# A change to a kernel

A Trainium2 kernel in raw Bass. Each change is traced through the code before it is run; then its result is given, and at the end why.

## The inputs

From the reference program:

~~~python
kernel_name = 'mk_perceiver_d2_seqx_r2_e4c3b0'
~~~

The reference program's inputs, by name, type and shape:

~~~text
x: float32 [1, 512, 512]
ctx_1024: float32 [1, 8192, 512]
mask_BxS2_bk0: bool [1, 8192]
mask_Bx1xSxS2_ik1: int32 [1, 1, 512, 8192]
L0_xattn_Wq: float32 [512, 512]
L0_xattn_bq: float32 [512]
L0_xattn_Wkv: float32 [1024, 512]
L0_xattn_bkv: float32 [1024]
L0_xattn_qn_w: float32 [32]
L0_xattn_qn_b: float32 [32]
L0_xattn_kn_w: float32 [32]
L0_xattn_kn_b: float32 [32]
L0_xattn_Wo: float32 [512, 512]
L0_xattn_bo: float32 [512]
L0_attn_w_qkv: float32 [512, 1536]
L0_attn_b_qkv: float32 [1536]
L0_attn_w_out: float32 [512, 512]
L0_attn_b_out: float32 [512]
L0_ffn_router: float32 [512, 8]
L0_ffn_W1: float32 [8, 512, 2048]
L0_ffn_W2: float32 [8, 2048, 512]
L1_xattn_Wq: float32 [512, 512]
L1_xattn_bq: float32 [512]
L1_xattn_Wk: float32 [512, 512]
L1_xattn_bk: float32 [512]
L1_xattn_Wv: float32 [512, 512]
L1_xattn_bv: float32 [512]
L1_xattn_Wo: float32 [512, 512]
L1_xattn_bo: float32 [512]
L1_attn_cantor_coords: float32 [1024]
L1_attn_Wq: float32 [512, 512]
L1_attn_Wk: float32 [512, 512]
L1_attn_Wv: float32 [512, 512]
L1_attn_Wo: float32 [512, 512]
L1_attn_bo: float32 [512]
L1_ffn_Wg: float32 [512, 8]
L1_ffn_W1: float32 [8, 512, 1024]
L1_ffn_W2: float32 [8, 1024, 512]
~~~

## The kernel

This version passes the check below. Parts that the changes do not touch are left out, as marked.

~~~python
import numpy as np
import concourse.bass as bass
from concourse import mybir
F32 = mybir.dt.float32
F32R = mybir.dt.float32r
BF16 = mybir.dt.bfloat16
I32 = mybir.dt.int32
U8 = mybir.dt.uint8
U32 = mybir.dt.uint32
ALU = mybir.AluOpType
ACT = mybir.ActivationFunctionType
AX = mybir.AxisListType
S, D, H, HD = 512, 512, 16, 32
SK, KT, NT = 8192, 128, 64
CHT = 4
# ... lines 16 to 23 left out
        self.sem, self.name, self.to = nc.alloc_semaphore(name), name, to
class Queue:
    def __init__(self, name):
        self.name, self.items, self.stack = name, [], []
    def __call__(self, fn, tok=None, n=1):
        self.items.append(("op", fn, tok, n))
    def take(self, tok, n=1):
        assert tok.to == self.name, (tok.name, tok.to, self.name)
        self.items.append(("take", tok, n))
# ... lines 33 to 35 left out
    def give(self, tok, n=1):
        self.items.append(("give", tok, n))
    def load(self, reg, src, lo, hi):
        self.items.append(("load", reg, src, lo, hi))
    def begin(self, kind, *what):
        self.stack.append((self.items, kind, what))
        self.items = []
    def end(self):
        body = self.items
        self.items, kind, what = self.stack.pop()
# ... lines 46 to 48 left out
    def _run(self, e, items, R):
        for it in items:
            if it[0] == "op":
                ins = it[1](e, R)
                if it[2] is not None:
# ... lines 54 to 60 left out
            elif it[0] == "load":
# ... lines 62 to 69 left out
def constants():
    p = np.arange(128)
    f = np.float32
    parts = {}
    parts["ident"] = np.eye(128, dtype=f)
    parts["identb"] = parts["ident"]
    c = np.arange(128)
    bs = np.zeros((128, 4, 128), f)
    bk = np.zeros((128, 4, 128), f)
# ... lines 79 to 88 stand in the diff
        og[:, g, 8 * g:8 * g + 8] = 1
    parts["og"] = og.reshape(128, 128)
    parts["up"] = (p[:, None] < c[None]).astype(f)
    parts["upb"] = parts["up"]
    parts["onesb"] = np.ones((128, 128), f)
    parts["tri"] = np.broadcast_to((np.arange(8)[:, None] > np.arange(8)[None]).astype(f).reshape(1, 64), (128, 64))
    parts["e8"] = np.broadcast_to(np.arange(8, dtype=f) * 8, (128, 8))
    parts["e4"] = np.broadcast_to(np.arange(8, dtype=f) * 4, (128, 8))
    parts["thr"] = np.broadcast_to(np.array(NV[:-1], f), (128, len(NV) - 1))
    parts["iota"] = np.broadcast_to(np.arange(72, dtype=f), (128, 72))
    parts["tm"] = (p[:, None] - NT).astype(f)
    parts["cq"] = np.where(c[None] < p[:, None], f(-BIG), f(0))
    parts["ck"] = np.where(p[:, None] < c[None], f(-BIG), f(0))
    r = np.arange(384)[None] - 128 - p[:, None]
    parts["bandq"] = np.where((r >= -32) & (r <= 31), f(0), f(-BIG))
    parts["bandk"] = np.where((r >= -31) & (r <= 32), f(0), f(-BIG))
    parts["z12"] = np.zeros((128, 12), f)
    parts["one"] = np.ones((128, 1), f)
    parts["e5"] = np.full((128, 1), 1e-5, f)
    parts["e6"] = np.full((128, 1), 1e-6, f)
    off, at = {}, 0
    for k, v in parts.items():
        off[k] = (at, v.shape[1])
        at += v.shape[1]
    return np.concatenate(list(parts.values()), 1), off
def build(nc, a, out, stop=99, dbg=None):
    q = {n: Queue(n) for n in ("pe", "act", "dve", "pool", "sp")}
    pe, act, dve, pool, sp = (q[n] for n in ("pe", "act", "dve", "pool", "sp"))
    toks = {}
    def T(name, to):
        if name not in toks:
            toks[name] = Tok(nc, name, to)
        assert toks[name].to == to, name
        return toks[name]
    base = (nc.sbuf_base + 31) // 32 * 32
    def sb(name, shape, dt, at):
        size = int(np.prod(shape[1:])) * {F32: 4, F32R: 4, I32: 4, BF16: 2, U8: 1}[dt]
        assert at % 32 == 0 and base + at + size <= nc.sbuf_usable_end, (name, at, size)
        return nc.alloc_sbuf_tensor_at(name, shape, dt, offset=base + at)
# ... lines 128 to 134 stand in the diff
    QST, KST, VT, RAW, CH, CL = 0, 32768, 65536, 73728, 81920, 90112
    PP, RR, AO, WK, WV, HL = 98304, 114688, 122880, 131072, 147456, 163840
    KC, SQ, STD, RSH, CON = 176128, 184320, 192512, 194560, 196608
    qst = sb("qst", [128, H, 512], F32R, QST)
    kst = sb("kst", [128, H, 512], F32R, KST)
    vt = sb("vt", [128, CHT, 512], F32, VT)
    raw = sb("raw", [128, CHT, 4, KT], F32, RAW)
    ch = sb("ch", [128, CHT, 4, KT], F32R, CH)
    cl = sb("cl", [128, CHT, 4, KT], F32R, CL)
# ... lines 144 to 146 left out
    wkh = sb("wkh", [128, 4, 512], F32R, WK)
    wkl = sb("wkl", [128, 4, 512], F32R, WK + 8192)
    wvh = sb("wvh", [128, 4, 512], F32R, WV)
    wvl = sb("wvl", [128, 4, 512], F32R, WV + 8192)
    hl = sb("hl", [128, 2, 3, 512], F32R, HL)
    kc = sb("kc", [128, 4, 512], F32, KC)
    sq = sb("sq", [128, 4, 512], F32, SQ)
    std = sb("std", [128, 512], F32, STD)
    rsl = sb("rsl", [128, 512], F32R, STD)
    rsh = sb("rsh", [128, 512], F32R, RSH)
# ... lines 157 to 169 left out
    chr_ = sb("chr", [128, 4, 512], F32, CH)
    wr1 = sb("wr1", [128, 4, 512], F32, KST)
    wr2 = sb("wr2", [128, 4, 512], F32, KST + 8192)
    rawf = raw[:].rearrange("p k c t -> p k (c t)")
    C = {}
    at = CON
    for k, dt in KEEP.items():
        C[k] = sb("c_" + k, [128, COFF[k][1]], dt, at)
# ... lines 178 to 180 left out
    def sm(name, n, dt=F32, parts=128):
        nonlocal at
        if name not in small:
            small[name] = sb(name, [parts, n], dt, at)
            at += (n * 4 + 31) // 32 * 32
        return small[name]
    mrow = nc.dram_tensor("mrow", (67, KT), F32).ap()
    ends = nc.dram_tensor("ends_in", (2, S), F32).ap()
    fr = {b: T("fr%d" % b, "pe") for b in range(8)}
    def load(dst, src, tok):
        sp(lambda e, R: e.dma_start(dst, src), tok, 16)
    load(cst[:], a["consts"], T("ld_c", "dve"))
    m32 = sm("m32", 32, I32)[0:NT, :]
    m8 = m32.bitcast(U8)
    load(m32, a["mask0"], T("ld_m", "dve"))
    bcol = sm("bcol", 32)
    load(bcol[:, 0:28], a["cols0"], T("ld_b", "dve"))
    bcol1 = sm("bcol1", 12)
    load(bcol1[:], a["cols1"], T("ld_b", "dve"))
    load(xs[:], a["x"], T("ld_x", "dve"))
    load(wk0[:], a["L0_xattn_WkT"], T("ld_k0", "dve"))
    load(wq0[:], a["L0_xattn_WqT"], T("ld_q0", "dve"))
    dve.take(T("ld_c", "dve"), 16)
    for k in KEEP:
        o, w = COFF[k]
        dve(lambda e, R, k=k, o=o, w=w: e.tensor_copy(C[k][:], cst[:, o:o + w]), T("con", "dve"))
    dve.take(T("con", "dve"), len(KEEP))
    for t in fr.values():
# ... lines 209 to 213 left out
    lst = sm("lst", NLIST + 4, I32)
    some = sm("some", 1)
    dchain = T("dchain", "dve")
    def chain(fn, tok=dchain):
# ... lines 218 to 223 stand in the diff
        chain(lambda e, R: e.tensor_scalar(neg[0:NT, :], keep, 1.0, BIG, ALU.subtract, ALU.mult), T("neg", "sp"))
        sp.take(T("neg", "sp"))
        sp(lambda e, R: e.dma_start(mrow[0:NT, :], neg[0:NT, :]), T("mrow", "sp"), 16)
# ... lines 227 to 230 left out
        pe(lambda e, R: e.matmul(ps[0:NT, 7, 0:1], C["up"][0:NT, 0:NT], act64, start=True, stop=True), T("pe_dve", "dve"))
        dve.take(T("pe_dve", "dve"))
        chain(lambda e, R: e.tensor_copy(rank[0:NT, :], ps[0:NT, 7, 0:1]))
        chain(lambda e, R: e.tensor_scalar(o64[0:NT, :], C["iota"][0:NT, 0:NLIST], rank[0:NT, :], act64, ALU.is_equal, ALU.mult),
              T("dve_pe", "pe"))
        pe.take(T("dve_pe", "pe"))
        pe(lambda e, R: e.matmul(ps[0:1, 7, 0:NLIST], C["tm"][0:NT, :], o64[0:NT, :], start=True, stop=True))
        pe(lambda e, R: e.matmul(ps[0:1, 7, 128:128 + NLIST], C["one"][0:NT, :], o64[0:NT, :], start=True, stop=True), T("pe_dve", "dve"))
# ... lines 239 to 244 left out
        dve(lambda e, R: e.tensor_scalar(lst[0:1, NLIST:NLIST + 1], occ[0:1, 0:1], 1.0, 1.0, ALU.max, ALU.subtract), dchain)
# ... lines 246 to 249 left out
    def load_all(reg, src, hi):
        for n in ("pe", "act", "dve", "pool", "sp"):
            q[n].take(T("l_n_" + n, n))
            q[n].load(reg, lambda R: src, 0, hi)
# ... lines 254 to 256 left out
    keep0, act0 = sm("keep0", 128), sm("act0", 1)
# ... lines 258 to 260 left out
    load(mrow[NT:NT + 3, :], a["mrows"], T("mrow2", "sp"))
    load(ends, a["ends"], T("mrow2", "sp"))
    sp.take(T("mrow2", "sp"), 32)
    make_list(keep0[0:NT, :], act0[0:NT, :])
    eps5, eps6 = C["e5"], C["e6"]
    def flat(w):
        return w[:].rearrange("p k c t -> p k (c t)")
    def split(src, hi, lo, ready, n, tok):
        if ready is not None:
            act.take(ready, n)
        act(lambda e, R: e.activation(hi, src, ACT.Copy), T("w_hi", "dve"))
        dve.take(T("w_hi", "dve"))
        dve(lambda e, R: e.tensor_tensor(lo, src, hi.bitcast(F32), ALU.subtract), tok)
# ... lines 274 to 279 left out
    def layernorm(x, y, yh, yl, banks):
        st, mv, sd, rs = sm("ln_st", 24), sm("ln_mv", 8), sm("ln_sd", 4), sm("ln_rs", 4)
# ... lines 282 to 293 left out
        for t in range(4):
# ... lines 295 to 302 left out
            act(lambda e, R, t=t, v=v: e.activation(yh[:, :, 128 * t:128 * t + 128], v, ACT.Copy), T("ln_rdy", "pe") if yl is None else T("ln_h", "dve"))
            if yl is not None:
                dve.take(T("ln_h", "dve"))
                dve(lambda e, R, t=t, v=v: e.tensor_tensor(yl[:, :, 128 * t:128 * t + 128], v, yh[:, :, 128 * t:128 * t + 128].bitcast(F32), ALU.subtract),
# ... lines 307 to 311 left out
    def product(o, wh, wl, xh, xl, tok, part=None):
        n = len(wh)
        ops = [(c, k) for c in range(n) for k in range(3)]
        half = len(ops) // 2
        for c, k in ops if part is None else ops[part * half:(part + 1) * half]:
            w, x = ((wh[c], xh[c]), (wl[c], xh[c]), (wh[c], xl[c]))[k]
            first, last = (c, k) == ops[0], (c, k) == ops[-1]
            pe(lambda e, R, w=w, x=x, first=first, last=last: e.matmul(o, w, x, start=first, stop=last), tok if last else None)
    class Heads:
        def __init__(self, wh, wl, xh, xl, bias, norm, dst, is_q, mask=False):
            self.wh, self.wl, self.xh, self.xl, self.bias, self.norm, self.dst, self.mask = wh, wl, xh, xl, bias, norm, dst, mask
            self.dup, self.lo = (1, 2) if is_q else (2, 1)
            self.gate = None if is_q else T("kq_free", "sp")
            self.done = T("qst_rdy" if is_q else "kst_rdy", "pe")
        def project(self, g, b, part=None):
            if part in (None, 0):
                pe.take(fr[b])
            product(ps[:, b, :], [self.wh[:, c, 128 * g:128 * g + 128] for c in range(4)], [self.wl[:, c, 128 * g:128 * g + 128] for c in range(4)],
                    self.xh, self.xl, T("hp_ps", "act"), part)
            if part == 0:
                return
            bias = self.bias[:, g:g + 1]
            act.take(T("hp_ps", "act"))
            if self.norm:
                if g == 0:
                    act.take(T("kc_free", "act"))
                act(lambda e, R: e.activation(sq[:, g, :], ps[:, b, :], ACT.Square, bias=bias), T("hp_sq", "pe"))
                act(lambda e, R: e.activation(kc[:, g, :], ps[:, b, :], ACT.Identity, bias=bias), fr[b])
            else:
                s = g % 2
# ... lines 342 to 392 stand in the diff
                sp.give(T("kc_free", "act"))
            if self.gate:
                sp.take(self.gate)
            for j in range(4):
                sp(lambda e, R, j=j: e.dma_start(self.dst[0:96, 4 * g + j, :].bitcast(F32), hl[32 * j:32 * j + 32, s, :, :].bitcast(F32)), d, 16)
            if self.mask:
# ... lines 399 to 407 stand in the diff
    xctx = a["ctxT"]
    mk1 = kst[104:105, 0, :]
    def idx(i, k):
        return lambda R: lst[0:1, bass.ds(i(R) * CHT + k, 1)]
    def load_chunk(i):
        sp.take(T("raw_free", "sp"))
        for k in range(CHT):
            sp.load("c%d" % k, idx(i, k), 0, NT)
# ... lines 416 to 421 stand in the diff
        sp.take(T("mk", "sp"), 16 * CHT)
    def split_chunk(k):
# ... lines 424 to 431 stand in the diff
        pe.take(T("c_rdy", "pe"))
        pe.give(T("raw_free", "sp"))
    def values(k, b, part=None):
        if part in (None, 0):
            pe.take(fr[b])
        product(ps[:, b, :], [ch[:, k, c, :] for c in range(4)], [cl[:, k, c, :] for c in range(4)],
                [wvh[:, c, :] for c in range(4)], [wvl[:, c, :] for c in range(4)], T("v_ps", "act"), part)
    def values_out(k, b):
        act.take(T("v_ps", "act"))
        act.take(T("vt_free", "act"))
        act(lambda e, R: e.activation(vt[:, k, :], ps[:, b, :], ACT.Copy), fr[b])
    def largest(rows):
        mx = sm("mx", 64)
# ... lines 445 to 458 left out
    def shift_rows(row):
        mx = sm("mx", 64)
# ... lines 461 to 463 left out
        for t in range(4):
            pe(lambda e, R, t=t: e.transpose(ps[0:H, 4, 128 * t:128 * t + 128], mx[:, 16 * t:16 * t + 16], C["ident"][:]),
               T("mx_t", "act") if t == 3 else None)
        act.take(T("mx_t", "act"))
        act(lambda e, R: e.activation(mh[0:H, :], ps[0:H, 4, :], ACT.Copy, scale=-1.0), T("mx_h", "dve"))
        dve.take(T("mx_h", "dve"))
        chain(lambda e, R: e.scalar_tensor_tensor(out=ml[0:H, :], in0=ps[0:H, 4, :], scalar=-1.0, in1=mh[0:H, :].bitcast(F32),
                                                  op0=ALU.mult, op1=ALU.subtract))
# ... lines 472 to 475 left out
        sp(lambda e, R: e.dma_start(qst[row + 1:row + 2, :, :].bitcast(F32), ml[0:H, :].bitcast(F32)), T("sh", "sp"), 16)
        sp.take(T("sh", "sp"), 32)
        sp.give(T("sh_rdy", "pe"))
# ... lines 479 to 485 stand in the diff
            if t == 0 and u == 0:
                pe.take(T("kst_rdy", "pe"))
# ... lines 488 to 490 left out
            pe(lambda e, R: e.matmul(ps[:, u, :], kst[0:99, h, KT * t:KT * t + KT], qst[0:99, h, :], start=True, stop=mask is None),
               T("qk", "act") if mask is None else None)
            if mask is not None:
                pe(lambda e, R: e.matmul(ps[:, u, :], C["identb"][:], mask[:, t, :], start=False, stop=True), T("qk", "act"))
# ... lines 495 to 497 left out
            if t != 3:
                act.take(T("pa_free", "act"))
            act(lambda e, R: e.activation(pp[:, 4 * (s % 2) + u, :], ps[:, u, :], ACT.Exp, scale=SCALE), fr[u])
        def pv(s):
# ... lines 502 to 504 left out
            for j in range(4):
                tok = T("s_ps", "dve") if t == 3 else T("vt_free", "act") if g == 3 else None
                pe(lambda e, R, j=j: e.matmul(ps[32 * j:32 * j + 32, 4 + g % 2, :], vt[:, t, 128 * g + 32 * j:128 * g + 32 * j + 32],
                                              pp[:, 4 * (s % 2) + j, :], start=(t == 0), stop=(t == 3), skip_group_check=True), tok if j == 3 else None)
        def adds(s):
# ... lines 510 to 512 left out
            for u in range(4):
                x = pp[:, 4 * (s % 2) + u, :]
                dve.take(T("p_rdy", "dve"))
                if t == 1:
                    y = pp[:, 4 * (1 - s % 2) + u, :]
# ... lines 518 to 526 stand in the diff
            dve.take(T("s_ps", "dve"))
# ... lines 528 to 546 stand in the diff
        pv(15)
        for u in range(4):
# ... lines 549 to 555 stand in the diff
            pe(lambda e, R, j=j: e.matmul(ps[32 * j:32 * j + 32, 6, :], C["og"][:, 32 * g:32 * g + 32], rr[:, j, :], start=False, stop=False,
                                          skip_group_check=True), T("rr_free", "dve") if j == 3 else None)
    sm_mh, sm_ml = (sb(n, [H, 512], F32R, HL + o) for n, o in (("mh", 0), ("ml", 2048)))
    zb = sm("zb", 256)[:].bitcast(BF16)
    bcc = sm("bcc", 8)
# ... lines 561 to 566 left out
    for k in range(4):
        pool(lambda e, R, k=k: e.dma_start(xrows[1024 + 64 * k:1088 + 64 * k, :].rearrange("p (b n) -> (p b) n", b=2), zb.bitcast(F32)), T("zr", "pool"), 16)
    def xattn(L):
# ... lines 570 to 575 stand in the diff
            dve.give(T("kq_free", "sp"), 4)
            dve.give(T("vt_free", "act"), 4)
            dve.take(T("ld_b", "dve"), 32)
# ... lines 579 to 583 left out
            chain(lambda e, R: e.tensor_tensor(bcc[:], bcol[:, 0:8], ps[:, 7, 0:8], ALU.subtract))
# ... lines 585 to 587 left out
            bias, bv = bcc, bcol[:, 8:12]
            qn, kn = (bcol[:, 12:13], bcol[:, 13:14]), (bcol[:, 14:15], bcol[:, 15:16])
        else:
            sp.take(T("xs_rdy", "sp"))
            sp(lambda e, R: e.dma_start(xsave, xs[:].rearrange("p t n -> p (t n)")), T("xsave", "sp"), 16)
            for w, n, d in ((wq0, "q", "act"), (wk0, "k", "act")):
                load(w[:], a[p + "W%sT" % n], T("ld_%s1" % n, d))
            sp.take(T("xsave", "sp"), 16)
# ... lines 596 to 601 stand in the diff
        load(wv0[:], a[p + "WvT"], T("ld_w", "act"))
        for w, ld, h, l, n in ((wq0, "ld_q0", wqh, wql, "wq_rdy"), (wk0, "ld_k0", wkh, wkl, "wk_rdy")):
            if L == 0:
                dve.take(T(ld, "dve"), 16)
                center_weight(w[:])
                dve.give(T("dve_act", "act"))
                split(w[:], h[:], l[:], T("dve_act", "act"), 1, T(n, "pe"))
            else:
# ... lines 610 to 615 stand in the diff
        if L == 0:
            sp.take(T("x_free", "sp"))
        row_of(qst[96:97], 66, 1)
        sp.take(T("q1", "sp"), 16)
        hq = Heads(wqh, wql, [yth[:, c, :] for c in range(4)], [ytl[:, c, :] for c in range(4)], bias[:, 0:4], qn, qst, True)
        hk = chunk_heads(bias[:, 4:8], kn)
# ... lines 622 to 627 stand in the diff
            hq.variance(4)
        pe.take(T("wv_rdy", "pe"))
        chunk_taken()
        values(0, 7)
        values_out(0, 7)
        values(1, 4)
        values_out(1, 4)
# ... lines 635 to 658 stand in the diff
        pe.take(T("qst_rdy", "pe"), 4)
        pe.take(T("kst_rdy", "pe"), 4)
        largest(97)
# ... lines 662 to 671 left out
        pe.take(T("sh_rdy", "pe"))
        pe.give(T("kst_rdy", "pe"), 4)
        for n in q:
# ... lines 675 to 713 stand in the diff
        general(L, hk, kn)
        dve.give(T("x_free", "sp"))
        sp.take(T("kq_free", "sp"), 4)
        sp.give(T("kq_free", "sp"), 4)
        load(wr1[:], a["L%d_attn_Wk" % L], T("ld_wk", "act"))
        load(wr2[:], a["L%d_attn_Wv" % L], T("ld_wv", "act"))
        sp.take(T("x_free", "sp"))
        load(xs[:].rearrange("p t n -> p (t n)"), a["x"].rearrange("p t n -> p (t n)") if L == 0 else xsave, T("ld_xb", "dve"))
        load(bo[:], a[p + "bo"].broadcast_to([128, 512]), T("ld_xb", "dve"))
        finish(bv, wkh, wkl, 2)
        pe.give(T("raw_free", "sp"))
    cnt, uni = sm("cnt", 64), sm("uni", 1)
# ... lines 726 to 746 left out
    def seen_keys():
        kt, k64, a64, u = sm("kt", 64), sm("keep0", 128), sm("act0", 1), sm("un", 64)
# ... lines 749 to 767 left out
        dve(lambda e, R: e.tensor_tensor(rsl[:], std[:], rsh[:].bitcast(F32), ALU.subtract), T("hp_rs", "pe"))
    mneg = sb("mneg", [128, CHT, 512], BF16, CL)
    rawi = sb("rawi", [128, CHT, 512], I32, RAW)
    bad = sm("bad", 1, I32)
    def judge(L):
        okc = sm("okc", 2)
        chain(lambda e, R: e.tensor_scalar(sq[:, 0, :], ps[:, 6, :], 1e25, None, ALU.is_le, ALU.add, accum_out=okc[:, 0:1]))
        if L == 1:
            chain(lambda e, R: e.tensor_tensor(okc[:, 0:1], okc[:, 0:1], uni[:], ALU.mult))
# ... lines 777 to 779 left out
        pe(lambda e, R: e.matmul(ps[0:1, 7, 0:1], okc[:, 0:1], C["one"][:], start=True, stop=True), T("pe_dve", "dve"))
        invert_sums()
        dve.take(T("pe_dve", "dve"))
        chain(lambda e, R: e.tensor_tensor(okc[0:1, 1:2], some[0:1, :], ps[0:1, 7, 0:1], ALU.mult))
# ... lines 784 to 787 left out
    def general(L, hk, kn):
# ... lines 789 to 791 left out
        pe.take(T("hp_rs", "pe"))
        pe.take(T("wo_rdy", "pe"))
        pe.take(T("wq_rdy", "pe"))
        pe.give(T("raw_free", "sp"))
        sp.take(T("raw_free", "sp"))
        load(rawf, a[p + "WkT"], T("g_w", "dve"))
        load(chr_[:], a[p + "WvT"], T("ld_w", "act"))
        dve.take(T("g_w", "dve"), 16)
        if L == 0:
            center_weight(rawf)
        dve.give(T("dve_act", "act"))
        split(rawf, wkh[:], wkl[:], T("dve_act", "act"), 1, T("wk_rdy", "pe"))
        split(chr_[:], wvh[:], wvl[:], T("ld_w", "act"), 16, T("wv_rdy", "pe"))
        pe.take(T("wk_rdy", "pe"))
        pe.take(T("wv_rdy", "pe"))
        pe.give(T("raw_free", "sp"))
        if L == 1:
            dve(lambda e, R: e.tensor_copy(lst[0:1, 0:NT], C["iota"][0:1, 0:NT]), dchain)
            dve(lambda e, R: e.memset(lst[0:1, NLIST + 1:NLIST + 2], NT // CHT), dchain)
            dve.take(dchain, 2)
            sp(lambda e, R: e.dma_start(mrow[0:NT, :], mrow[NT + 1:NT + 2, :].broadcast_to([NT, KT])), T("mrow", "sp"), 16)
# ... lines 813 to 818 stand in the diff
        def chunk(with_values):
            load_chunk(lambda R: R["i"])
# ... lines 821 to 834 stand in the diff
                    values_out(k, (7, 4)[k % 2])
            for b in (4, 7):
                pe.take(fr[b])
                pe.give(fr[b])
            pe.give(T("raw_free", "sp"))
            if L == 1:
                sp.take(T("raw_free", "sp"))
                sp(lambda e, R: e.dma_start(rawi[:], a["mkeys"][bass.ds(R["i"] * CHT, CHT)].rearrange("k p n -> p k n")), T("g_w", "dve"), 16)
                dve.take(T("g_w", "dve"), 16)
                dve(lambda e, R: e.tensor_scalar(mneg[:], rawi[:], 1, -BIG, ALU.is_equal, ALU.mult), T("dve_pe", "pe"))
                pe.take(T("dve_pe", "pe"))
                pe.give(T("raw_free", "sp"))
# ... lines 847 to 850 left out
        for h in range(H):
            for t in range(4):
                b = t
                pe.take(fr[b])
                pe(lambda e, R, h=h, t=t, b=b: e.matmul(ps[:, b, :], qst[0:97, h, 128 * t:128 * t + 128], kst[0:97, h, :], start=True, stop=L == 0,
                                                                   skip_group_check=L == 1),
                   T("mx_ps", "dve") if L == 0 else None)
                if L == 1:
                    for k in range(CHT):
                        pe(lambda e, R, k=k, t=t, b=b: e.matmul(ps[:, b, KT * k:KT * k + KT], mneg[:, k, 128 * t:128 * t + 128], C["identb"][:],
                                                                start=False, stop=True, skip_group_check=True), T("mx_ps", "dve") if k == CHT - 1 else None)
# ... lines 862 to 871 left out
        if L == 1:
# ... lines 873 to 878 left out
            for h in range(H):
                dve(lambda e, R, h=h: e.tensor_tensor(qst[0:96, h, :], qst[0:96, h, :].bitcast(F32), al_[0:96, :], ALU.mult), dchain)
# ... lines 881 to 888 left out
            dve.begin("if", lambda R: R["ng"] == 0)
            chain(lambda e, R: e.memset(ao[:], float("nan")))
            dve.end()
# ... lines 892 to 898 stand in the diff
        dve.take(T("rr_free", "dve"))
        invert_sums()
        sp.take(T("raw_free", "sp"))
        load(rawf, a[p + "WoT"], T("ld_w", "act"))
        load(chr_[:], a["L%d_attn_Wq" % L], T("ld_wq", "act"))
        split(rawf, wkh[:], wkl[:], T("ld_w", "act"), 16, T("wo_rdy", "pe"))
        split(chr_[:], wvh[:], wvl[:], T("ld_wq", "act"), 16, T("wq_rdy", "pe"))
        for n in q:
            q[n].end()
    def finish(bv, woh, wol, loads):
        ah, al = ([w[:, g].rearrange("p c t -> p (c t)") for g in range(4)] for w in (ch, cl))
        pe.take(T("hp_rs", "pe"))
        for g in range(4):
            b = g
            pe.take(fr[b])
            pe(lambda e, R, g=g, b=b: e.matmul(ps[:, b, :], C["bs"][:, 128 * g:128 * g + 128], rsh[:], start=True, stop=False))
            pe(lambda e, R, g=g, b=b: e.matmul(ps[:, b, :], C["bs"][:, 128 * g:128 * g + 128], rsl[:], start=False, stop=True), T("hp_rb", "dve"))
            dve.take(T("hp_rb", "dve"))
            t = sq[:, g, :]
            chain(lambda e, R, g=g, b=b, t=t: e.tensor_tensor(t, ao[:, g, :], ps[:, b, :], ALU.mult))
# ... lines 919 to 921 left out
            act(lambda e, R, g=g, t=t: e.activation(ah[g], t, ACT.Identity, bias=bv[:, g:g + 1]), T("at_h", "dve"))
            dve.take(T("at_h", "dve"))
            dve(lambda e, R, g=g, t=t: e.scalar_tensor_tensor(out=al[g], in0=t, scalar=bv[:, g:g + 1], in1=ah[g].bitcast(F32), op0=ALU.add, op1=ALU.subtract),
# ... lines 925 to 929 left out
        pe.take(T("wo_rdy", "pe"))
# ... lines 931 to 939 left out
    def sattn(L):
        yh, yl = ([w[:, c, :] for c in range(4)] for w in (yth1, ytl1))
        layernorm(xs, y1, yth1, ytl1, (4, 5, 6, 7))
        if L == 0:
            bias = bcol[:, 16:28]
            keys_of = lambda t: (128 * t, 512 - 128 * t)
            queries_of = lambda t: (0, 128 * t + 128)
            out_q = lambda t, w: (0, 128, C["cq"][:])
            out_k = lambda t, w: (w - 128, 128, C["ck"][:])
            order, ns = (3, 2, 1, 0), 96
        else:
            bias = C["z12"][:]
            keys_of = queries_of = lambda t: (min(max(128 * t - 64, 0), 256), 256)
            band = lambda n: lambda t, w: (0, 256, C[n][:, 128 + keys_of(t)[0] - 128 * t:384 + keys_of(t)[0] - 128 * t])
# ... lines 954 to 956 left out
        pe.take(T("wq_rdy", "pe"))
        hq = Heads(wvh, wvl, yh, yl, bias[:, 0:4], None, qst, True)
        hk = Heads(wkh, wkl, yh, yl, bias[:, 4:8], None, kst, False)
# ... lines 960 to 966 stand in the diff
        pe.give(T("kst_ok", "sp"))
        sp.take(T("raw_free", "sp"))
        load(rawf, a["L%d_attn_Wo" % L], T("ld_w", "act"))
        sp.take(T("kst_ok", "sp"))
        row_of(kst[ns:ns + 2], 66, 2)
        if L == 1:
            often = std[0:2, :]
            load(often, a["often"], T("ld_of", "act"))
            split(often, rsh[0:2, :], rsl[0:2, :], T("ld_of", "act"), 16, T("of_rdy", "pe"))
# ... lines 976 to 978 left out
            for k in range(2):
                for n, w in ((0, rsh), (1, rsl)):
# ... lines 981 to 985 left out
        for t in range(4):
            b = (7, 4, 7, 4)[t]
            pe.take(fr[b])
            product(ps[:, b, :], [x[:, 128 * t:128 * t + 128] for x in yh], [x[:, 128 * t:128 * t + 128] for x in yl],
# ... lines 990 to 997 stand in the diff
        pe.take(T("kst_rdy", "pe"), 4)
        mx = sm("mx", 64)
        v = mx[:].rearrange("p (t h) -> p h t", h=H)
        n = 0
        for h in range(H):
            for t in range(4):
# ... lines 1004 to 1008 left out
                pe(lambda e, R, h=h, t=t, b=b, k0=k0, w=w: e.matmul(ps[:, b, 0:w], qst[0:ns, h, 128 * t:128 * t + 128], kst[0:ns, h, k0:k0 + w],
                                                                   start=True, stop=False, skip_group_check=True))
                pe(lambda e, R, b=b, o=o, ow=ow, m=m: e.matmul(ps[:, b, o:o + ow], C["identb"][:], m, start=False, stop=True, skip_group_check=True),
# ... lines 1012 to 1024 left out
        def pv(s):
# ... lines 1026 to 1028 left out
            first, last = s % 4 == 0, s % 4 == 3
            if first:
                pe.take(fr[b])
                if L == 1:
                    pe(lambda e, R: e.matmul(ps[:, b, :], zb[:, 0:128], zb, start=True, stop=False, skip_group_check=True))
            for j in range(4):
                pe(lambda e, R, j=j: e.matmul(ps[32 * j:32 * j + 32, b, q0:q0 + w], vt[:, t, 128 * g + 32 * j:128 * g + 32 * j + 32],
                                              pp[:, 4 * (s % 2) + j, 0:w], start=first and L == 0, stop=last, skip_group_check=True))
            for j in range(4):
                pe(lambda e, R, j=j: e.matmul(ps[32 * j:32 * j + 32, 6, q0:q0 + w], C["og"][:, 32 * g:32 * g + 32], pp[:, 4 * (s % 2) + j, 0:w],
                                              start=False, stop=False, skip_group_check=True), T("s_ps", "dve") if last and j == 3 else None)
# ... lines 1040 to 1068 left out
    ring = sb("ring", [128, 8, 4, 4, 128], F32, QST)
# ... lines 1070 to 1084 left out
    def route(L):
# ... lines 1086 to 1155 left out
        first, tx = rs("first", 8), rs("tx", 64)
# ... lines 1157 to 1238 left out
    def moe(L):
# ... lines 1240 to 1299 left out
        def item(N):
# ... lines 1301 to 1325 left out
            for f in range(FT):
# ... lines 1327 to 1333 left out
                for d in range(4):
                    last = d == 3 and f % 4 == 3
# ... lines 1336 to 1421 left out
        for n, on in (("pe", blk.tensor), ("act", blk.scalar), ("dve", blk.vector), ("pool", blk.gpsimd), ("sp", blk.sync)):
            on(lambda e, n=n: q[n].run(e))
def arrange(I):
# ... lines 1425 to 1460 left out
    for L, r in ((0, "router"), (1, "Wg")):
# ... lines 1462 to 1469 left out
    A["cols0"] = c(np.concatenate([col(f["L0_xattn_bq"]), col(bkv[:512]), col(bkv[512:])]
                                  + [np.tile(f["L0_xattn_" + n], 4)[:, None] for n in ("qn_w", "qn_b", "kn_w", "kn_b")]
# ... lines 1472 to 1483 left out
~~~

## The check

Each version is built for the chip and then run in the instruction-level simulator with its race detector on. The run must end, and the outputs must be finite and agree with the reference within bounds. A version can fail by a data race, a semaphore race, a deadlock, NaN or inf, wrong values, a read of memory that it has not written, or a refusal by the build. The simulator fills memory that was never written with NaN and refuses most reads of bytes that still belong to an earlier tile. The race detector takes semaphore waits and drains, with what follows from them, as order. Queue order serves between TensorE's matmuls and transposes, except in the row-tile case below; on another engine it does not order a compute instruction's write after an earlier compute instruction's read, whatever the distance. It also counts as data races, when nothing orders them, two engines on one PSUM bank and 32-partition quadrant, reads included; two matmuls from different row tiles of one tiling mode into one bank and quadrant; and two Pool instructions in which different Q7 cores both read or both write the same 16 partitions, the cores being counted from each operand's start partition. A wait on an engine's compute instruction covers its earlier compute instructions. Most reads of SBUF or PSUM bytes last written under another tensor's name are refused, padding included.

## Change 1, to the kernel above

~~~diff
--- before.py
+++ after.py
@@ -79,10 +79,10 @@
     for g in range(4):
         for j in range(4):
             bs[32 * j + 8 * g, g, 32 * j:32 * j + 32] = 1
-            bk[32 * g + 8 * j, g, 32 * j:32 * j + 32] = 1
+            bk[4 * g + j::32, g, 32 * j:32 * j + 32] = 1
     parts["bs"] = bs.reshape(128, 512)
     parts["bk"] = bk.reshape(128, 512)
-    parts["blk32"] = ((p[:, None] // 32) == (np.arange(32)[None] // 8)).astype(f) / f(32)
+    parts["blk4"] = ((p[:, None] // 32) == (np.arange(44)[None] - 12)).astype(f) / f(32)
     parts["blkb"] = ((p[:, None] // 32) == (c[None] // 32)).astype(f) / f(32)
     og = np.zeros((128, 4, 32), f)
     for g in range(4):
@@ -128,7 +128,7 @@
     ps = nc.alloc_psum_tensor("ps", [128, 8, 512], F32)
     _, COFF = constants()
     CW = sum(w for _, w in COFF.values())
-    KEEP = {"ident": F32, "bs": F32R, "bk": F32R, "blk32": F32, "og": F32, "up": F32,
+    KEEP = {"ident": F32, "bs": F32R, "bk": F32R, "blk4": F32, "og": F32, "up": F32,
             "upb": BF16, "onesb": BF16, "tri": F32, "e8": F32, "e4": F32, "thr": F32,
             "bandq": BF16, "bandk": BF16, "z12": F32,
             "iota": F32, "tm": F32, "cq": BF16, "ck": BF16, "identb": BF16, "one": F32, "e5": F32, "e6": F32}
@@ -218,6 +218,12 @@
         dve(fn, tok)
         if tok is dchain:
             dve.take(dchain)
+    achain = T("achain", "act")
+    dev = sm("dev", 128)
+    hot = sm("hot", 1)
+    def want_exp():
+        act(lambda e, R: e.activation(hot[:], C["one"][:], ACT.Exp), achain)
+        act.take(achain)
     def make_list(keep, act64):
         neg = sm("neg", 128)
         rank, occ, o64 = sm("rank", 1), sm("occ", NLIST), sm("o64", NLIST)
@@ -342,51 +348,68 @@
                 act.take(T("hl_free", "act"))
                 act(lambda e, R: e.activation(hl[:, s, self.dup, :], ps[:, b, :], ACT.Identity, bias=bias), T("hp_dup", "sp"))
                 act(lambda e, R: e.activation(hl[:, s, 0, :], ps[:, b, :], ACT.Identity, bias=bias), T("hp_hi", "dve"))
+        def low(self, g, b):
+            if not self.norm:
+                s, bias = g % 2, self.bias[:, g:g + 1]
                 dve.take(T("hp_hi", "dve"))
                 chain(lambda e, R: e.scalar_tensor_tensor(out=hl[:, s, self.lo, :], in0=ps[:, b, :], scalar=bias,
                                                           in1=hl[:, s, 0, :].bitcast(F32), op0=ALU.add, op1=ALU.subtract))
                 dve.give(T("hp_lo", "sp"))
                 dve.give(fr[b])
         def variance(self, b):
+            self.deviation(b)
+            self.invert()
+        def deviation(self, b):
             pe.take(T("hp_sq", "pe"), 4)
             pe.take(fr[b])
             for g in range(4):
-                pe(lambda e, R, g=g: e.matmul(ps[32 * g:32 * g + 32, b, :], C["blk32"][:], sq[:, g, :], start=True, stop=True),
-                   T("hp_var", "act") if g == 3 else None)
+                for t in range(4):
+                    pe(lambda e, R, g=g, t=t: e.matmul(ps[32 * t:32 * t + 32, b, 0:128], C["blk4"][:, 12 - 4 * g:44 - 4 * g], sq[:, g, 128 * t:128 * t + 128],
+                                                       start=g == 0, stop=g == 3, skip_group_check=True), T("hp_var", "act") if g == 3 and t == 3 else None)
             act.take(T("hp_var", "act"))
-            act(lambda e, R: e.activation(std[:], ps[:, b, :], ACT.Sqrt, bias=eps6[:, 0:1]), T("hp_std", "dve"))
+            act(lambda e, R: e.activation(dev[:], ps[:, b, 0:128], ACT.Sqrt, bias=eps6[:, 0:1]), achain)
+            act.take(achain)
+            act.give(fr[b])
+            act.give(T("hp_std", "dve"))
+            want_exp()
+        def invert(self):
             dve.take(T("hp_std", "dve"))
-            dve.give(fr[b])
-            chain(lambda e, R: e.reciprocal(std[:], std[:]))
-            chain(lambda e, R: e.tensor_copy(rsh[:], std[:]))
-            dve(lambda e, R: e.tensor_tensor(rsl[:], std[:], rsh[:].bitcast(F32), ALU.subtract), T("hp_rs", "pe"))
+            chain(lambda e, R: e.reciprocal(dev[:], dev[:]))
+            for t in range(4):
+                dve(lambda e, R, t=t: e.tensor_copy(rsh[32 * t:32 * t + 32, 128 * t:128 * t + 128], dev[32 * t:32 * t + 32, :]), dchain)
+            dve.take(dchain, 4)
+            for t in range(4):
+                dve(lambda e, R, t=t: e.tensor_tensor(rsl[32 * t:32 * t + 32, 128 * t:128 * t + 128], dev[32 * t:32 * t + 32, :],
+                                                      rsh[32 * t:32 * t + 32, 128 * t:128 * t + 128].bitcast(F32), ALU.subtract),
+                    T("hp_rs", "pe") if t == 3 else None)
         def scale(self, g, b):
-            w, bb = self.norm
             if g == 0:
                 pe.take(T("hp_rs", "pe"))
             pe.take(fr[b])
             pe(lambda e, R: e.matmul(ps[:, b, :], C["bk"][:, 128 * g:128 * g + 128], rsh[:], start=True, stop=False))
             pe(lambda e, R: e.matmul(ps[:, b, :], C["bk"][:, 128 * g:128 * g + 128], rsl[:], start=False, stop=True), T("hp_rb", "dve"))
+        def scaled(self, g, b):
+            x = kc[:, g, :]
             dve.take(T("hp_rb", "dve"))
-            x, s = kc[:, g, :], g % 2
-            chain(lambda e, R: e.tensor_tensor(x, x, ps[:, b, :], ALU.mult))
+            chain(lambda e, R: e.scalar_tensor_tensor(out=x, in0=x, scalar=self.norm[0], in1=ps[:, b, :], op0=ALU.mult, op1=ALU.mult))
             dve.give(fr[b])
-            dve(lambda e, R: e.tensor_scalar(x, x, w, bb, ALU.mult, ALU.add), T("hp_t", "act"))
+            dve.give(T("hp_t", "act"))
+        def parts(self, g):
+            x, s, bb = kc[:, g, :], g % 2, self.norm[1]
             act.take(T("hp_t", "act"))
             act.take(T("hl_free", "act"))
-            act(lambda e, R: e.activation(hl[:, s, 0, :], x, ACT.Copy), T("hp_hi", "dve"))
-            act(lambda e, R: e.activation(hl[:, s, self.dup, :], x, ACT.Copy), T("hp_dup", "sp"))
+            act(lambda e, R: e.activation(hl[:, s, 0, :], x, ACT.Identity, bias=bb), T("hp_hi", "dve"))
+            act(lambda e, R: e.activation(hl[:, s, self.dup, :], x, ACT.Identity, bias=bb), T("hp_dup", "sp"))
             dve.take(T("hp_hi", "dve"))
-            dve(lambda e, R: e.tensor_tensor(hl[:, s, self.lo, :], x, hl[:, s, 0, :].bitcast(F32), ALU.subtract), T("hp_lo", "sp"))
-        def stack(self, ahead=1):
-            for g in range(4 + ahead):
-                if g < 4:
-                    self.stack_out(g)
-                if g >= ahead:
-                    self.stack_wait(g - ahead)
+            dve(lambda e, R: e.scalar_tensor_tensor(out=hl[:, s, self.lo, :], in0=x, scalar=bb, in1=hl[:, s, 0, :].bitcast(F32),
+                                                    op0=ALU.add, op1=ALU.subtract), T("hp_lo", "sp"))
+        def stack(self):
+            for g in range(4):
+                self.stack_out(g)
+                self.stack_wait(g)
         def stack_out(self, g):
             s = g % 2
-            d = T("st%d" % s, "sp")
+            d = T("st%d" % s, "pool")
             sp.take(T("hp_dup", "sp"))
             sp.take(T("hp_lo", "sp"))
             if self.norm and g == 3:
@@ -399,9 +422,11 @@
                 sp(lambda e, R: e.dma_start(self.dst[96:97, 4 * g:4 * g + 4, :].bitcast(F32),
                                             mk1.rearrange("a (b t) -> a b t", b=1).bitcast(F32).broadcast_to([1, 4, 512])), d, 16)
         def stack_wait(self, g):
-            sp.take(T("st%d" % (g % 2), "sp"), 80 if self.mask else 64)
-            sp.give(self.done)
-            sp.give(T("hl_free", "act"))
+            pool.take(T("st%d" % (g % 2), "pool"), 80 if self.mask else 64)
+            pool.give(self.done)
+            pool.give(T("hl_free", "act"))
+            if self.mask and g == 3:
+                pool.give(T("mk_free", "sp"))
     def row_of(dst, i, rows):
         sp(lambda e, R: e.dma_start(dst.rearrange("p h (b t) -> p (h b) t", t=KT).bitcast(F32),
                                     mrow[i:i + 1, :].rearrange("a (b t) -> a b t", b=1).broadcast_to([rows, 4 * H, KT])), T("q1", "sp"), 16)
@@ -416,6 +441,7 @@
             sp(lambda e, R, k=k: e.dma_start(raw[:, k, :, :].rearrange("p c t -> p (c t)"),
                                              xctx[bass.ds(R["c%d" % k], 1)].rearrange("a p n -> (a p) n")), T("ld_ctx", "act"), 16)
     def load_mask(i):
+        sp.take(T("mk_free", "sp"))
         for k in range(CHT):
             sp.load("m%d" % k, idx(i, k), 0, NT)
             sp(lambda e, R, k=k: e.dma_start(mk1[:, KT * k:KT * k + KT].bitcast(F32), mrow[bass.ds(R["m%d" % k], 1), :]), T("mk", "sp"), 16)
@@ -424,8 +450,13 @@
         if k == 0:
             act.take(T("ld_ctx", "act"), 16 * CHT)
         act(lambda e, R: e.activation(ch[:, k], raw[:, k], ACT.Copy), T("c_hi", "dve"))
+    def split_chunk_low(k):
         dve.take(T("c_hi", "dve"))
         dve(lambda e, R: e.tensor_tensor(cl[:, k], raw[:, k], ch[:, k].bitcast(F32), ALU.subtract), T("c_rdy", "pe") if k == CHT - 1 else None)
+    def zero_rs():
+        for w in (rsh, rsl):
+            dve(lambda e, R, w=w: e.memset(w[:].bitcast(F32), 0.0), dchain)
+        dve.take(dchain, 2)
     def chunk_heads(bias, norm):
         return Heads(wkh, wkl, [ch[:, :, c, :] for c in range(4)], [cl[:, :, c, :] for c in range(4)], bias, norm, kst, False, True)
     def chunk_taken():
@@ -479,7 +510,7 @@
     def zero_sums():
         pe.take(fr[6])
         pe(lambda e, R: e.matmul(ps[:, 6, :], zb[:, 0:128], zb, start=True, stop=False, skip_group_check=True))
-    def attend(during, mask=None):
+    def attend(before, after, mask=None):
         def qk(s, u):
             g, t = s // 4, s % 4
             h = 4 * g + u
@@ -518,9 +549,12 @@
                     dve(lambda e, R, u=u, x=x, y=y: e.tensor_tensor(rr[:, u, :], x, y, ALU.add), T("pa_free", "act"))
                 elif t:
                     dve(lambda e, R, u=u, x=x: e.tensor_tensor(rr[:, u, :], rr[:, u, :], x, ALU.add), T("pa", "dve"))
+                    if u:
+                        dve.take(T("pa", "dve"))
+                        dve.give(T("pa_free", "act"))
             if t >= 2:
-                dve.take(T("pa", "dve"), 4)
-                dve.give(T("pa_free", "act"), 4)
+                dve.take(T("pa", "dve"))
+                dve.give(T("pa_free", "act"))
                 if t == 3:
                     dve.give(T("r_rdy", "pe"))
         def group_done(g):
@@ -528,19 +562,25 @@
             if g == 3:
                 dve.give(T("vt_free", "act"))
             dve(lambda e, R: e.tensor_tensor(ao[:, g, :], ao[:, g, :], ps[:, 4 + g % 2, :], ALU.add), fr[4 + g % 2])
-        pe.take(fr[7])
-        pe.give(fr[7])
+        want_exp()
         for s in range(16):
             for u in range(4):
                 qk(s, u)
-            if s % 4 == 1:
-                sums((s // 4 - 1) % 4)
+            before(s)
+            if s in (1, 4):
+                b = {1: 7, 4: 5}[s]
+                pe.take(fr[b])
+                pe.give(fr[b])
+            if s == 13:
+                sums(2)
             if s:
                 pv(s - 1)
-                if s % 4 == 0:
-                    group_done(s // 4 - 1)
+                if s in (1, 5, 9):
+                    sums((s // 4 - 1) % 4)
                 adds(s - 1)
-            during(s)
+            if s in (4, 8, 12):
+                group_done(s // 4 - 1)
+            after(s)
         for u in range(4):
             pe.take(fr[u])
             pe.give(T("p_rdy", "dve"))
@@ -549,7 +589,7 @@
             pe.give(fr[u])
         group_done(3)
         adds(15)
-        during(16)
+        after(16)
     def sums(g):
         pe.take(T("r_rdy", "pe"))
         for j in range(4):
@@ -570,6 +610,7 @@
         p = "L%d_xattn_" % L
         if L == 0:
             act.give(T("raw_free", "sp"))
+            act.give(T("mk_free", "sp"))
             dve.give(T("kc_free", "act"))
             dve.give(T("pa_free", "act"), 8)
             dve.give(T("hl_free", "act"), 2)
@@ -596,6 +637,8 @@
             sp.give(T("xs_free", "dve"))
             seen_keys()
             bias, bv, qn, kn = bcol1, bcol1[:, 8:12], None, None
+        if kn:
+            zero_rs()
         layernorm(xs, y0, yth, ytl, (4, 5, 6, 7))
         load_all("nl", lst[0:1, NLIST:NLIST + 1], 15)
         load_chunk(lambda R: 0)
@@ -610,6 +653,7 @@
                 split(w[:], h[:], l[:], T("ld_" + n[1] + "1", "act"), 16, T(n, "pe"))
         for k in range(CHT):
             split_chunk(k)
+            split_chunk_low(k)
         split(wv0[:], wvh[:], wvl[:], T("ld_w", "act"), 16, T("wv_rdy", "pe"))
         ln_take((4, 5, 6, 7))
         pe.take(T("wq_rdy", "pe"))
@@ -622,6 +666,7 @@
         B = (7, 4, 5, 7)
         for g in range(4):
             hq.project(g, B[g])
+            hq.low(g, B[g])
         act.give(T("kst_ok", "sp"))
         hq.stack()
         if qn:
@@ -635,24 +680,28 @@
         if qn:
             for g in range(4):
                 hq.scale(g, (2, 3)[g % 2])
+                hq.scaled(g, (2, 3)[g % 2])
+                hq.parts(g)
         pe.take(T("wk_rdy", "pe"))
         sp.take(T("kst_ok", "sp"))
         load_mask(lambda R: 0)
         hk.stack()
         for g in range(4):
             hk.project(g, (5, 0, 1, 5)[g])
+            hk.low(g, (5, 0, 1, 5)[g])
         if kn:
             hk.variance(0)
         values(2, 7)
         values_out(2, 7)
-        values(3, 4)
-        values_out(3, 4)
         if kn:
             for g in range(4):
                 hk.scale(g, (2, 3)[g % 2])
+                hk.scaled(g, (2, 3)[g % 2])
+                hk.parts(g)
         load_chunk(lambda R: 1)
-        for k in range(CHT):
+        for k in range(CHT - 1):
             split_chunk(k)
+            split_chunk_low(k)
         row_of(kst[97:99], 66, 2)
         sp.take(T("q1", "sp"), 16)
         sp.give(T("ones_rdy", "pe"))
@@ -675,39 +724,71 @@
             q[n].begin("loop", "nl", "i")
         load_chunk(lambda R: R["i"] + 2)
         load_mask(lambda R: R["i"] + 1)
-        hk.stack(1 if kn else 0)
-        half = {s: (s // 2, s % 2) for s in range(8)} if kn else {0: (0, 0), 1: (0, 1), 2: (1, 0), 3: (1, 1), 5: (2, 0), 6: (2, 1), 9: (3, 0), 10: (3, 1)}
-        def during(s):
+        hk.stack()
+        if kn:
+            keys = {2: (0,), 3: (1,), 4: (2,), 5: (3,), 6: (4, 5), 7: (6, 7)}
+            rbs, vals = {10: 0, 11: 1, 12: 2, 13: 3}, {11: (0,), 12: (1,)}
+        else:
+            keys = {2: (0,), 3: (1,), 4: (2,), 5: (3,), 6: (4,), 7: (5,), 9: (6,), 10: (7,)}
+            rbs, vals = {}, {11: (0,), 12: (1,)}
+        vals.update({13: (2,), 14: (3,), 15: (4, 5)})
+        VB = (7, 4, 7, 5)
+        def before(s):
             if s == 0:
+                values(3, VB[3])
+            if s == 2:
                 chunk_taken()
-            if s in half:
-                hk.project(half[s][0], 7, half[s][1])
-            if kn:
-                if s == 8:
-                    hk.variance(7)
-                if s in (10, 11):
-                    for k, b in enumerate((5, 7)):
-                        hk.scale(2 * (s - 10) + k, b)
-            if 13 <= s:
-                k = s - 13
-                values_out(k, (7, 4)[k % 2])
+            for k in keys.get(s, ()):
+                hk.project(k // 2, 7, k % 2)
+            if kn and s == 8:
+                hk.deviation(7)
+            for k in vals.get(s, ()):
+                values(k // 2, VB[k // 2], k % 2)
+            if s in rbs:
+                hk.scale(rbs[s], 5)
+        def after(s):
+            for k in keys.get(s, ()):
+                if k % 2:
+                    hk.low(k // 2, 7)
+            if s in rbs:
+                hk.scaled(rbs[s], 5)
+            if kn and s == 8:
+                hk.invert()
+            if s - 1 in rbs:
+                hk.parts(rbs[s - 1])
+            last = {1: 3, 15: 0, 16: 1}.get(s)
+            if last is not None:
+                split_chunk_low(last)
+            k = {14: 0, 15: 1, 16: 2, 0: 3}.get(s)
+            if k is not None:
+                values_out(k, VB[k])
                 split_chunk(k)
-            if 12 <= s < 16:
-                values(s - 12, (7, 4)[s % 2])
-        attend(during)
+            if s == 16:
+                split_chunk_low(2)
+        attend(before, after)
         for n in q:
             q[n].end()
-        pe.take(T("c_rdy", "pe"))
-        pe.give(T("raw_free", "sp"))
-        sp.take(T("raw_free", "sp"))
-        load(rawf, a[p + "WoT"], T("ld_w", "act"))
-        load(chr_[:], a["L%d_attn_Wq" % L], T("ld_wq", "act"))
+        def first(s):
+            if s == 0:
+                values(3, VB[3])
+            if s == 2:
+                chunk_taken()
+                sp.take(T("raw_free", "sp"))
+                load(rawf, a[p + "WoT"], T("ld_w", "act"))
+                load(chr_[:], a["L%d_attn_Wq" % L], T("ld_wq", "act"))
         def rest(s):
-            if s == 4:
-                split(rawf, wkh[:], wkl[:], T("ld_w", "act"), 16, T("wo_rdy", "pe"))
-            if s == 8:
-                split(chr_[:], wvh[:], wvl[:], T("ld_wq", "act"), 16, T("wq_rdy", "pe"))
-        attend(rest)
+            if s == 0:
+                values_out(3, VB[3])
+                split_chunk(3)
+            if s == 1:
+                split_chunk_low(3)
+            if 5 <= s <= 8:
+                k = s - 5
+                split(rawf[:, k], wkh[:, k], wkl[:, k], T("ld_w", "act") if k == 0 else None, 16, T("wo_rdy", "pe") if k == 3 else None)
+            if 10 <= s <= 13:
+                k = s - 10
+                split(chr_[:, k], wvh[:, k], wvl[:, k], T("ld_wq", "act") if k == 0 else None, 16, T("wq_rdy", "pe") if k == 3 else None)
+        attend(first, rest)
         sums(3)
         dve.take(T("rr_free", "dve"))
         judge(L)
@@ -813,6 +894,8 @@
             sp.take(T("mrow", "sp"), 16)
         tell_all()
         load_all("ng", lst[0:1, NLIST + 1:NLIST + 2], 16)
+        if kn:
+            zero_rs()
         mx, mc = sm("mx", 64), sm("mc", 4)
         v = mx[:].rearrange("p (t h) -> p h t", h=H)
         chain(lambda e, R: e.memset(mx[:], -2 * BIG))
@@ -821,14 +904,18 @@
             load_mask(lambda R: R["i"])
             for k in range(CHT):
                 split_chunk(k)
+                split_chunk_low(k)
             pe.take(T("c_rdy", "pe"))
             hk.stack()
             for g in range(4):
                 hk.project(g, 7)
+                hk.low(g, 7)
             if kn:
                 hk.variance(7)
                 for g in range(4):
                     hk.scale(g, 7)
+                    hk.scaled(g, 7)
+                    hk.parts(g)
             if with_values:
                 for k in range(CHT):
                     values(k, (7, 4)[k % 2])
@@ -892,7 +979,7 @@
         for n in q:
             q[n].begin("loop", "ng", "i")
         chunk(True)
-        attend(lambda s: None, mneg if L == 1 else None)
+        attend(lambda s: None, lambda s: None, mneg if L == 1 else None)
         for n in q:
             q[n].end()
         sums(3)
@@ -960,7 +1047,8 @@
         split(wr1[:], wkh[:], wkl[:], T("ld_wk", "act"), 16, T("wk_rdy", "pe"))
         split(wr2[:], flat(ch), flat(cl), T("ld_wv", "act"), 16, T("wv_rdy", "pe"))
         for g in range(4):
-            hq.project(g, (0, 1, 2, 3)[g])
+            hq.project(g, g)
+            hq.low(g, g)
         hq.stack()
         pe.take(T("wk_rdy", "pe"))
         pe.take(T("wv_rdy", "pe"))
@@ -990,8 +1078,11 @@
                     [flat(ch)[:, c, :] for c in range(4)], [flat(cl)[:, c, :] for c in range(4)], T("v_ps", "act"))
             values_out(t, b)
         for g in range(4):
-            hk.project(g, (0, 1, 2, 3)[g])
+            hk.project(g, g)
+            hk.low(g, g)
         hk.stack()
+        pool.give(T("bo_free", "sp"))
+        sp.take(T("bo_free", "sp"))
         load(bo[:], a["L%d_attn_bo" % L].broadcast_to([128, 512]), T("ld_xb", "dve"))
         split(rawf, wkh[:], wkl[:], T("ld_w", "act"), 16, T("wo_rdy", "pe"))
         pe.take(T("qst_rdy", "pe"), 4)
~~~

### Trace

1. The diff in order:
   - `bk` gets rows `4g+j::32`. `blk32` [128,32] becomes `blk4` [128,44] in `parts` and `KEEP`.
   - `achain`, `dev` (512 B), `hot` and `want_exp` are new.
   - `Heads`: `low` is split from `project`, and `variance` becomes `deviation` plus `invert`. Variances are packed in `ps[32t.., b, 0:128]`, and `rsh`/`rsl` become block diagonal. `scale` splits into `scaled` and `parts`.
   - `stack_wait` moves from sp to pool, with `st0`/`st1` now addressed to pool. `mk_free` and `bo_free` are added.
   - `split_chunk_low` and `zero_rs` are new.
   - `attend(before, after)`: waits on fr7 at s=1 and fr5 at s=4, a new place for `sums` and `group_done`, and `pa` returned one at a time.
   - `xattn`: values(3) is delayed into the next attend, bank 5. The final attend gets `first`/`rest` with sliced splits. `general` and `sattn` are adapted.

2. Does the packed variance land where `bk` reads it? `C["blk4"][:, 12-4g:44-4g]` has column m equal to 1/32 where p//32 = m-4g, so row 32t+4g+j holds head 4g+j for tokens 128t..128t+127. For g=3 the slice is 0:32, for g=0 it is 12:44, both inside 44. `start=g==0` is issued once per t. The Trainium skill's PSUM page says that start clears only the bank and quadrants written, so t=1 does not clear t=0. Rows 16..31 get zero, whose root of eps is finite. Column block 32j of `bk` sums rows 4g+j, 36+4g+j and so on. Only the row of the token's own block is nonzero, provided the rest of `rsh`/`rsl` is zero.

3. Who writes those zeros? `zero_rs()` runs `if kn` before layernorm and again in `general`, after `invert_sums` filled the tensors. It uses the names `rsh` and `rsl`, so later PE reads of `rsl` do not meet bytes of `std`. No printed line writes `std` between it and the scales. The hidden bodies of layernorm and `largest` cannot be judged.

4. Rewrites of `dev` and `rsh`: hk's Sqrt follows `act.take(hp_var)`. Its PE matmuls come after `pe.take(hp_rs)` of hq, whose increment sits on the last DVE read of `dev`. `rsh` is rewritten after DVE took `hp_rb` of all four scales. `kc` is read by DVE after `hp_std`, given behind the `achain` wait, which also covers ACT's earlier `kc` writes. Operands start in equal quadrants (dev[32t], rsh[32t]), and the fused `scaled` has a single PSUM tensor input. Closed.

5. Which sp orderings vanish with the moved `stack_wait`?
   - Slot reuse: hl_free starts at 2. g=2 waits for pool's give after 64 (80) on st0, so g=0 and g=2 DMAs never share st0 in flight.
   - `mk1`: `load_mask` takes `mk_free`, initially 1 from ACT. Each masked stack gives one at g==3. Prologue 1-1+1, each trip -1+1, leaving 1 for `general` and for L=1.
   - `mh`/`ml` over HL: PE takes four qst_rdy and four kst_rdy, given by pool after the DMAs, before the transposes that ACT waits on.
   - `wr1` over KST: sp takes four kq_free, given after PE had kst_rdy.
   - `bo` in `sattn`: `pool.give(bo_free)` follows the four waits. All closed by these lines.

6. Chunk pipeline. The prologue runs values 0,1,2 of chunk 0 and splits k=0..2 of chunk 1, so `ch[:,3]` still holds chunk 0.
   - Trip 0: values(3,5) at s=0, then `values_out` and `split_chunk(3)`. ACT took `v_ps`, so the ch[:,3] write follows PE's read. The low part at s=1 gives `c_rdy`, and `chunk_taken` at s=2 frees raw for chunk 2.
   - Keys of chunk 1 run at s=2..7 (L=0) or 2..10 (L=1), values 0..2 at s=11..15. Splits of k=0,1,2 come after s=14,15,16, each behind its `v_ps`.
   - `vt_free`: 4 initially, 3 taken in the prologue, 4 taken and 4 given per trip, 1 taken in the final attend, which gives 4. Balanced.

7. Are `vt` writes ordered before `pv`? pv(0) at s=1 needs bank 4, whose token comes from values_out(1,4), in trip 0 by way of `shift_rows`, after values_out(0,7). The fr7 take at s=1 covers vt[2]. The fr5 take at s=4 precedes pv(3) and covers vt[3].

8. Banks 4, 5 and 7 in a middle trip: group 1 uses bank 5 through pv(7) at s=8, and group_done(1) frees it. scale(0..3,5) use it at s=10..13. At s=13 pv(12) needs fr5 from scaled(3), behind adds(12) on DVE. Could that hang? adds(12) needs `p_rdy`, whose giving line in `qk` is left out; the four qk(13) calls precede pv(12). DVE parts(1) needs ACT's `hp_hi`, behind exponentials whose matmuls are already issued. No cycle. values(1,4) at s=13 follows group_done(2) at s=12; values(2,7) at s=15 follows values_out(0,7) after s=14.

9. `pa` and sums: with t>=2, takes are 3 inside the loop plus 1, gives likewise 4. The take after op u is met by op u-1, one engine's in-order completions. Per group 12 gives against 12 takes of `pa_free`. sums(0) at s=5 needs r_rdy from adds(3) at s=4 and precedes adds(5) at s=6, which rewrites `rr`; sums(2) at s=13 precedes adds(13) at s=14. Moving group_done behind adds keeps s_ps from pv(s-1) already issued.

10. L=1 keys: `low(0)` after s=3 gives fr7 before project(1) at s=4. hl_free for g=2 needs the stack of g=0, gated by kq_free of attention group 0, which is past by s=7; g=3 at s=10 needs group 1 past s=7. No cycle.

11. Final attend: `first(2)` loads rawf and `chr_` after `c_rdy`, which covers ACT's ch and DVE's cl writes, and PE's values(3) read came earlier. Split slices wait on `ld_w` at k=0 only; the single DMA covers all. wvh is overwritten from s=10, after `v_ps` of values(3). In `general`, empty hooks leave fr5 and fr7 available.

12. Space: dev, hot and the wider `blk4` add about 600 B per partition. The total of small tensors cannot be formed from the printed lines.

13. No fault follows from the printed lines. The riskiest access is the hl, mk1 and kst reuse after sp stopped waiting, closed by pool's gives of `hl_free`, `mk_free` and `kst_rdy`. Remaining doubt lies in hidden lines and the space total. The forecast is that the version passes.

Verdict before the run: it passes the check (chance of passing: 77 in 100).

### Result

The version passed the check.

## Why change 1 passed

A near version failed with a data race:

~~~text
RaceCondition: Single-core race (core 0)
WRITE(bo_69) without proper synchronization with prior op READ(hl_62) that updates st1 to 16, but this WRITE only waited on st1 >= 0 since its last clear or decrement (960 increments before that are not counted). Both are SDMA packets (numbered per (queue, engine) ring, over the whole run, in the order their producers registered them): prior is packets on HWDGE queue of SP (qSPDynamicHW) engines 0,1,2,3,4,5,6,7,8,9,10,11,12,13,14,15 (#183 on engine 0); current is packets on HWDGE queue of SP (qSPDynamicHW) engines 0,1,2,3,4,5,6,7,8,9,10,11,12,13,14,15 (#187 on engine 0): the two DMAs spray the [cut]
[cut]
~~~

From that version to this one:

~~~diff
--- before.py
+++ after.py
@@ -349,4 +349,7 @@
                 act(lambda e, R: e.activation(hl[:, s, self.dup, :], ps[:, b, :], ACT.Identity, bias=bias), T("hp_dup", "sp"))
                 act(lambda e, R: e.activation(hl[:, s, 0, :], ps[:, b, :], ACT.Identity, bias=bias), T("hp_hi", "dve"))
+        def low(self, g, b):
+            if not self.norm:
+                s, bias = g % 2, self.bias[:, g:g + 1]
                 dve.take(T("hp_hi", "dve"))
                 chain(lambda e, R: e.scalar_tensor_tensor(out=hl[:, s, self.lo, :], in0=ps[:, b, :], scalar=bias,
@@ -664,4 +667,5 @@
         for g in range(4):
             hq.project(g, B[g])
+            hq.low(g, B[g])
         act.give(T("kst_ok", "sp"))
         hq.stack()
@@ -685,4 +689,5 @@
         for g in range(4):
             hk.project(g, (5, 0, 1, 5)[g])
+            hk.low(g, (5, 0, 1, 5)[g])
         if kn:
             hk.variance(0)
@@ -743,4 +748,7 @@
                 hk.scale(rbs[s], 5)
         def after(s):
+            for k in keys.get(s, ()):
+                if k % 2:
+                    hk.low(k // 2, 7)
             if s in rbs:
                 hk.scaled(rbs[s], 5)
@@ -902,4 +910,5 @@
             for g in range(4):
                 hk.project(g, 7)
+                hk.low(g, 7)
             if kn:
                 hk.variance(7)
@@ -1039,5 +1048,6 @@
         split(wr2[:], flat(ch), flat(cl), T("ld_wv", "act"), 16, T("wv_rdy", "pe"))
         for g in range(4):
-            hq.project(g, (0, 1, 2, 3)[g])
+            hq.project(g, g)
+            hq.low(g, g)
         hq.stack()
         pe.take(T("wk_rdy", "pe"))
@@ -1069,6 +1079,9 @@
             values_out(t, b)
         for g in range(4):
-            hk.project(g, (0, 1, 2, 3)[g])
+            hk.project(g, g)
+            hk.low(g, g)
         hk.stack()
+        pool.give(T("bo_free", "sp"))
+        sp.take(T("bo_free", "sp"))
         load(bo[:], a["L%d_attn_bo" % L].broadcast_to([128, 512]), T("ld_xb", "dve"))
         split(rawf, wkh[:], wkl[:], T("ld_w", "act"), 16, T("wo_rdy", "pe"))
~~~

The easiest place to break was the move of `stack_wait` from `sp` to `pool`. After it, the sync queue no longer waits on `st0` or `st1` before its next DMA. In `sattn` that next DMA, after `hk.stack()`, loads `bo`. The message shows that `bo` reuses bytes of `hl`; the line that places `bo` is left out.

The passing version has `pool.give(T("bo_free", "sp"))` behind pool's four stack waits, and `sp.take(T("bo_free", "sp"))` before the load.

The near version lacks both lines. Its detector names WRITE(bo_69) against READ(hl_62), which "updates st1 to 16", with the write having waited only on st1 >= 0. Both are DMAs on SP's queue. The read is likely one of the stack copies of g=3 in `sattn`.

The rule that decides it is in the Trainium skill's DMA page: nothing orders DMAs across the 16 engines, on one queue either, and the dependent DMA is to be issued after a wait on the earlier one's semaphore. The message applies the same rule: it names the engines of both and how the two DMAs spray.

The other differing hunks move the `low` half of the key and query split. They neither order nor disorder this pair. In the passing version the other reuses are closed by `hl_free`, by `mk_free`, and by PE's waits on `qst_rdy` and `kst_rdy`.

The trace in hindsight. The forecast was right. Step 5 decided it: it asked which orders leave `sp` with the moved wait and named "`pool.give(bo_free)` follows the four waits", the very line the near version lacks.

Step 2 is false where it says "rows 4g+j, 36+4g+j": `bk[4 * g + j::32, ...]` gives 4g+j, 32+4g+j, 64+4g+j and 96+4g+j. The zero argument holds with those rows.

Left-out lines carry part of step 3 (the bodies of layernorm and `largest`), part of step 5 (where `bo` lies and the giver of `kq_free`), step 8 (the giver of `p_rdy`), part of step 10 (`kq_free`) and step 12 (the space total). The pass settles the space doubt and the hang questions in the simulator, not on a chip.

To carry over. When a semaphore wait after DMAs moves from the queue that issues them to another engine, list every later DMA of the issuing queue that reuses the same bytes, loads under another name included, and find the token that carries the wait back.
